# A change to a kernel

A Trainium2 kernel in raw Bass. Each change is traced through the code before it is run; then its result is given, and at the end why.

## The inputs

From the reference program:

~~~python
kernel_name = 'mk_sandwich_d1_jaxref_r4_adb6c4'
~~~

The reference program's inputs, by name, type and shape:

~~~text
L0_attn_hidden_states: float32 [4, 1024, 256]
L0_attn_attention_mask: float32 [4, 256]
L0_attn_rel_embeddings: float32 [128, 256]
L0_attn_Wq: float32 [256, 256]
L0_attn_bq: float32 [256]
L0_attn_Wk: float32 [256, 256]
L0_attn_bk: float32 [256]
L0_attn_Wv: float32 [256, 256]
L0_attn_bv: float32 [256]
L0_attn_Wo: float32 [256, 256]
L0_attn_bo: float32 [256]
L0_attn_ln_scale: float32 [256]
L0_attn_ln_bias: float32 [256]
L0_ffn_W1: float32 [8, 256, 1024]
L0_ffn_b1: float32 [8, 1024]
L0_ffn_W2: float32 [8, 1024, 256]
L0_ffn_b2: float32 [8, 256]
L0_ffn_Wr: float32 [256, 8]
L0_ffn_br: float32 [8]
~~~

## The kernel

This version passes the check below. Parts that the changes do not touch are left out, as marked.

~~~python
from contextlib import ExitStack
import numpy as np
import concourse.bass as bass
from concourse import mybir
from concourse.alu_op_type import AluOpType as ALU
F32 = mybir.dt.float32
BF16 = mybir.dt.bfloat16
I32 = mybir.dt.int32
U32 = mybir.dt.uint32
ACT = mybir.ActivationFunctionType
AX = mybir.AxisListType
P = 128
B, S, D = 4, 1024, 256
TOK = B * S
NT = TOK // P
H, DH = 16, 16
N = B * H
QT = S // P
SPAN = 64
NBUCKET = 2 * SPAN
MAX_REL = 128
SCALE = float(1.0 / np.sqrt(np.float32(DH * 3)))
E, HID = 8, 1024
ET = NT + E - 1
W3 = 3 * P
BAND = 2 * P - 1
PARTS = 3
# ... lines 28 to 35 stand in the diff
ROUND = float(1.5 * 2 ** 23)
def buckets():
    rel = np.arange(-(S - 1), S)
    mid = SPAN // 2
    a = np.where((rel < mid) & (rel > -mid), mid - 1, np.abs(rel))
    ratio = np.log((a / mid).astype(np.float32)) / np.float32(np.log(np.float32((MAX_REL - 1) / mid)))
    far = np.ceil(ratio * np.float32(mid - 1)) + mid
    return rel, np.where(a <= mid, a, far * np.sign(rel)).astype(np.int64)
def constants():
# ... lines 45 to 49 left out
    for r in range(P, S):
        assert (c2p(r), p2c(r), c2p(-r), p2c(-r)) == (right, right, left, left)
    pick = np.zeros((2, NBUCKET, 2 * P), np.float32)
    for v in range(BAND):
        for tab, r, table in ((0, P - 1 - v, c2p), (1, v - (P - 1), p2c)):
            pick[tab, table(r), v] += 1
            pick[tab, right, v] -= 1
# ... lines 57 to 59 left out
    masks = np.zeros((P, 5, P), np.float32)
    masks[:, 0] = m > k
    masks[:, 1] = m < k
    masks[:, 2] = k < m
    masks[:, 3] = 1.0
    masks[:, 4] = k == m
    fold = np.zeros((P, DH), np.float32)
    fold[np.arange(P), np.arange(P) % 32 % DH] = np.arange(P) % 32 < DH
    side = np.zeros((P, 2, 8), np.float32)
    side[np.arange(P), :, np.arange(P) // DH] = 1.0
    steps = np.zeros((P, ET + 8 + P + NT), np.float32)
    steps[:, :ET + 8 + P] = np.concatenate([np.arange(ET), np.arange(8), np.arange(P)])
    steps[:, ET + 8 + P:] = np.arange(NT)[None, :] * P + np.arange(P)[:, None] + 1
    sel = np.zeros((P, E), np.float32)
    for j in range(4):
        sel[32 * j:32 * j + E] = 1.0 - np.eye(E)
    return dict(c_pick=pick, c_masks=masks, c_fold=fold, c_side=side, c_steps=steps, c_sel=sel)
def build(nc, x, Wq, bq, Wk, bk, Wv, bv, Wo, bo, rel_emb, ln_s, ln_b, W1, b1, W2, b2, Wr, br,
          c_pick, c_masks, c_fold, c_side, c_steps, c_sel, out):
    ctx = ExitStack()
    with ctx:
        sem = Rack(lambda name: ctx.enter_context(nc.semaphore(name)))
# ... lines 82 to 88 stand in the diff
        skew_d = dram("skew_d", [2 * P * 2 * QT * 2 * P + 2 * P])
        posT_d = dram("posT_d", [P, 2 * 2 * 8])
        ctx_d = dram("ctx_d", [N, P, 2 * P])
        share_d = dram("share_d", [N, S])
        rows_d = dram("rows_d", [TOK, 2 * D])
        bias_d, total_d = dram("bias_d", [E, HID]), dram("total_d", [E, D])
        spread(nc, sem, Wk, bk, rel_emb, c_pick, c_masks, c_side, pick_d, posT_d)
        spent = sem.spend()
        project(nc, sem, spent, x, Wq, bq, Wk, bk, Wv, bv, bo, c_masks, posT_d, xn_d, split_d, far_d, v_d)
        sem.take_back(spent)
        spent = sem.spend()
        attend(nc, sem, spent, c_masks, split_d, far_d, v_d, pick_d, skew_d, ctx_d)
# ... lines 101 to 105 left out
        mix(nc, sem, spent, x, xn_d, ctx_d, share_d, Wo, ln_s, ln_b, Wr, br, b1, W2, b2, c_masks, c_steps, c_sel, rows_d, bias_d,
            total_d, w2_all, idx_in, idx_out, expert)
        sem.take_back(spent)
        experts(nc, sem, W1, c_masks, bias_d, total_d, rows_d, w2_all, idx_in, idx_out, expert, out)
# ... lines 110 to 113 left out
        semaphore = self.free.pop() if self.free else self.new(name)
# ... lines 115 to 121 left out
def view(t, offset, dims):
    return bass.AP(tensor=t, offset=offset, ap=dims)
class Stages:
    def __init__(self, semaphore, *names):
        self.sem, self.names = semaphore, names
    def after(self, step, name):
        return step * len(self.names) + (self.names.index(name) + 2)
    def before(self, step):
        return step * len(self.names) + 1
def spread(nc, sem, Wk, bk, rel_emb, c_pick, c_masks, c_side, pick_d, posT_d):
    with ExitStack() as ctx:
        def sb(name, shape, dt=F32):
            return ctx.enter_context(nc.sbuf_tensor("s_" + name, shape, dt))
# ... lines 135 to 139 left out
        masks = sb("masks", [P, 5, P])
# ... lines 141 to 148 left out
        part = sb("part", [P, PARTS, 2, 2, 2 * P], BF16)
# ... lines 150 to 155 left out
        def _(sp):
            loads = [(wk[:, :, :], Wk.rearrange("(k p) n -> p k n", p=P)),
                     (bk_row[:, :], bk.rearrange("(a n) -> a n", a=1)),
                     (pick[:, 0, :], c_pick[0, :, :]), (pick[:, 1, :], c_pick[1, :, :]),
                     (masks[:, :, :], c_masks), (side[:, :, :], c_side), (rel[:, :], rel_emb)]
            assert len(loads) == 7
            for dst, src in loads:
                sp.dma_start(dst, src, allow_slow_non_contiguous=True).then_inc(loaded, 16)
# ... lines 164 to 171 stand in the diff
                                         part[:, n, tab, c, :]).then_inc(stored, 16)
            sp.dma_start(posT_d[:, :], far_w[:, :, :, :].rearrange("p c h s -> p (c h s)")).then_inc(stored, 16)
            sp.wait_ge(stored, 16 * (4 * TERMS + 1))
        @block.tensor
        def _(pe):
            pe.wait_ge(loaded, 16 * 7)
            ident = masks[:, 4, :]
            for c in range(2):
# ... lines 180 to 184 left out
            nc.tensor.matmul(pos_ps[:, :], masks[0:1, 3, :], bk_row[:, :], start=False, stop=True).then_inc(pe_made, 1)
            pe.wait_ge(act_made, 2)
            for c in range(2):
                nc.tensor.transpose(posT_ps[:, c, :], pos[:, c * P:(c + 1) * P], ident)
                for tab in range(2):
                    last = nc.tensor.matmul(pick_ps[:, tab, c, :], pos[:, c * P:(c + 1) * P], pick[:, tab, :],
# ... lines 191 to 193 left out
        def _(act):
# ... lines 195 to 200 left out
            for tab in range(2):
                last = nc.scalar.copy(pick32[:, tab, :, :], pick_ps[:, tab, :, :])
            last.then_inc(act_made, 1)
            act.wait_ge(act_made, 4)
            nc.scalar.copy(part[:, 0, :, :, :], pick32[:, :, :, :]).then_inc(act_made, 1)
            act.wait_ge(dve_made, 2)
            nc.scalar.copy(part[:, 1, :, :, :], rest[:, :, :, :]).then_inc(act_made, 1)
        @block.vector
        def _(dve):
# ... lines 210 to 216 left out
            nc.vector.tensor_tensor(rest[:, :, :, :], pick32[:, :, :, :], part[:, 0, :, :, :], ALU.subtract).then_inc(dve_made, 1)
            dve.wait_ge(act_made, 6)
            nc.vector.tensor_tensor(part[:, 2, :, :, :], rest[:, :, :, :], part[:, 1, :, :, :], ALU.subtract).then_inc(dve_made, 1)
def project(nc, sem, spent, x, Wq, bq, Wk, bk, Wv, bv, bo, c_masks, posT_d, xn_d, split_d, far_d, v_d):
    G = 512
    GT = G // P
    NG = TOK // G
    XB, NB = 4, 3
    with ExitStack() as ctx:
        def sb(name, shape, dt=F32):
            return ctx.enter_context(nc.sbuf_tensor("p_" + name, shape, dt))
# ... lines 228 to 232 left out
        masks = sb("masks", [P, 5, P])
# ... lines 234 to 243 left out
        part = [sb(f"part{i}", [P, PARTS, 4, G], BF16) for i in range(2)]
        far_rest = sb("far_rest", [P, G])
        far_part = [sb(f"far_part{i}", [P, PARTS, G], BF16) for i in range(2)]
# ... lines 247 to 262 left out
        def live(g):
            return 0 <= g < NG
        block = ctx.enter_context(nc.Block())
        @block.sync
        def _(sp):
            def load(g):
                if g >= XB:
                    sp.wait_ge(xn_made, GT * (g - XB + 1))
                sp.dma_start(xt[g % XB][:, :, :], view(x.tensor, g * G * D, [[D, P], [P * D, GT], [1, D]])
# ... lines 272 to 275 left out
            loads = [(masks[:, :, :], c_masks),
# ... lines 277 to 281 left out
                     (bv_b[:, :], view(bv.tensor, 0, [[0, P], [1, D]])),
                     (bo_b[:, :], view(bo.tensor, 0, [[0, P], [1, D]]))]
            assert len(loads) == 8
            for dst, src in loads:
                sp.dma_start(dst, src, allow_slow_non_contiguous=True).then_inc(loaded, 16)
# ... lines 287 to 290 left out
            for s in range(-2, NG + 1):
                g = s + 2
                if live(g):
                    sp.wait_ge(xnb_made, g + 1)
                    sp.dma_start(view(xn_d, g * G * D, [[D, P], [P * D, GT], [1, D]]), xnb[g % 2][:, :, :]
                                 ).then_inc(xn_out[g % 2], 16)
                    if live(g + XB):
                        load(g + XB)
                g = s - 1
                if live(g):
# ... lines 301 to 310 stand in the diff
                        at = (m // 2 * N + b * H + m % 2 * 8) * 2 * PARTS * S + half * G
                        sp.dma_start(view(far_d, at, [[PARTS * S, 16], [S, PARTS], [1, G]]),
                                     far_part[g % 2][32 * m:32 * m + 16, :, :]).then_inc(far_out[g % 2], 16)
                g = s
                if live(g):
                    sp.wait_ge(v_kept, g + 1)
                    sp.dma_start(view(v_d, g * G * VROW, [[VROW, P], [P * VROW, GT], [1, VROW]]), v32[g % 2][:, :, :]
                                 ).then_inc(v_out[g % 2], 16)
# ... lines 319 to 324 left out
        def _(dve):
# ... lines 326 to 328 left out
            for s in range(-3, NG + 1):
                g = s + 2
                if live(g):
# ... lines 332 to 337 left out
                if live(g):
# ... lines 339 to 344 left out
                    nc.vector.tensor_tensor(part[g % 2][:, 2, :, :], rest[:, :, :], part[g % 2][:, 1, :, :], ALU.subtract
# ... lines 346 to 350 left out
                if live(g):
# ... lines 352 to 362 left out
                if live(g):
# ... lines 364 to 369 left out
                    nc.vector.tensor_tensor(v32[g % 2][:, :, 0:H * VDIM].rearrange("p t (h e) -> p t h e", e=VDIM)[:, :, :, 0:DH],
                                            v_ps[:, :, :].rearrange("p t (h e) -> p t h e", e=DH),
                                            bv_b[:, :].rearrange("p (h e) -> p h e", e=DH).unsqueeze(1).to_broadcast([P, GT, H, DH]),
# ... lines 373 to 376 left out
                    nc.vector.tensor_tensor(rest[:, :, :], qk32[g % 2][:, :, :], part[g % 2][:, 0, :, :], ALU.subtract
                                            ).then_inc(rest_made, 1)
        @block.scalar
        def _(act):
# ... lines 381 to 398 left out
            for s in range(-2, NG + 1):
                ahead, g, back = s + 2, s, s - 1
                if live(ahead):
                    root_of(ahead)
                if live(g):
# ... lines 404 to 406 left out
                if live(back):
# ... lines 408 to 411 left out
                if live(g):
                    keep_qk(g, 1)
                if live(ahead):
                    normal(ahead, 0)
                    normal(ahead, 1)
                if live(g):
                    keep_qk(g, 2)
                if live(back):
                    act.wait_ge(rest_made, back + 1)
                    nc.scalar.copy(part[back % 2][:, 1, :, :], rest[:, :, :]).then_inc(mid_made, 1)
                if live(g):
                    keep_qk(g, 3)
                if live(ahead):
                    normal(ahead, 2)
                    normal(ahead, 3)
                if live(back):
                    act.wait_ge(far_rest_made, back + 1)
                    nc.scalar.copy(far_part[back % 2][:, 1, :], far_rest[:, :]).then_inc(far_mid_made, 1)
                if live(s + 1):
# ... lines 431 to 434 left out
                if live(g):
# ... lines 436 to 438 left out
                    nc.scalar.copy(part[g % 2][:, 0, :, :], qk32[g % 2][:, :, :]).then_inc(hi_made, 1)
        @block.tensor
        def _(pe):
            def turn(g):
# ... lines 443 to 445 left out
                for t in range(GT):
                    for k in range(2):
                        last = nc.tensor.transpose(xT_ps[:, k, t * P:(t + 1) * P], xn[g % NB][:, t, k * P:(k + 1) * P],
                                                   masks[:, 4, :])
# ... lines 450 to 479 left out
        def _(pool):
            pool.wait_ge(loaded, 16 * 9)
            for g in range(NG):
                pool.wait_ge(xn_made, GT * (g + 1))
                if g >= 2:
                    pool.wait_ge(xn_out[g % 2], 16 * (g // 2))
                nc.gpsimd.tensor_tensor(xnb[g % 2][:, :, :], xn[g % NB][:, :, :],
                                        bo_b[:, :].unsqueeze(1).to_broadcast([P, GT, D]), ALU.add).then_inc(xnb_made, 1)
def attend(nc, sem, spent, c_masks, split_d, far_d, v_d, pick_d, skew_d, ctx_d):
# ... lines 489 to 495 stand in the diff
    SPOT = 2 * P
    TABLE = QT * SPOT
    PITCH = 2 * TABLE
    PIECES = ((0, 3), (3, QT))
    EDGES = ((0, 3), (3, QT - 1))
    TS = N * QT
    COLUMNS = [([0], [1, 2, 3], [4, 5, 6, 7]), ([0, 1], [2, 3], [4, 5, 6, 7]), ([1, 2], [3, 4], [0], [5, 6, 7]),
               ([2, 3], [4, 5], [0, 1], [6, 7]), ([3, 4], [5, 6], [0, 1, 2], [7]), ([4, 5], [6, 7], [0, 1, 2, 3]),
               ([5, 6], [7], [0], [1, 2, 3, 4]), ([6, 7], [0, 1], [2, 3, 4, 5])]
    with ExitStack() as ctx:
        def sb(name, shape, dt=F32):
            return ctx.enter_context(nc.sbuf_tensor("t_" + name, shape, dt))
        def ps(name, shape):
# ... lines 509 to 515 stand in the diff
        table = sb("table", [P, 2, 2, 4, SPOT])
        side = [sb(f"side{i}", [P, 2, QT]) for i in range(2)]
        near = [sb(f"near{i}", [P, 2, QT, W3]) for i in range(2)]
        band = [sb(f"band{i}", [P, QT, W3]) for i in range(2)]
        most, peak = sb("most", [P, 2, 2]), sb("peak", [P, 2, 2])
        top = [sb(f"top{i}", [P, QT]) for i in range(2)]
        top_rest = sb("top_rest", [P, 2, QT])
        top_part = [sb(f"top_part{i}", [P, PARTS, QT], BF16) for i in range(2)]
        topT = [sb(f"topT{i}", [PARTS * QT, P], BF16) for i in range(2)]
        probsT = [sb(f"probsT{i}", [P, S]) for i in range(3)]
        made = [sb(f"made{i}", [P, 2 * P]) for i in range(2)]
        scores_ps = [ps(f"scores{i}", [P, S]) for i in range(2)]
# ... lines 528 to 534 stand in the diff
        skew_out = [[sem(f"t_skew_out{i}{h}") for h in range(2)] for i in range(2)]
        skew_in = [[sem(f"t_skew_in{i}{h}") for h in range(2)] for i in range(2)]
        ctx_out = [sem(f"t_ctx_out{i}") for i in range(2)]
        table_made, table_kept = sem("t_table_made"), sem("t_table_kept")
        side_kept, edge_made, near_made = sem("t_side_kept"), sem("t_edge_made"), sem("t_near_made")
        scored, seen, peaked, leveled = sem("t_scored"), sem("t_seen"), sem("t_peaked"), sem("t_leveled")
        split_made, top_turned, top_kept = sem("t_split_made"), sem("t_top_turned"), sem("t_top_kept")
        flipped, expd, summed, sum_kept = sem("t_flipped"), sem("t_expd"), sem("t_summed"), sem("t_sum_kept")
        def live(s):
            return 0 <= s < TS
        def band_of(t):
            return max(t - 1, 0), min(t + 2, QT)
# ... lines 547 to 576 stand in the diff
                    sp.wait_ge(seen, (n - 2) * QT + 4 * h + 4)
                sp.wait_ge(skew_out[n % 2][h], 16 * (n // 2 + 1))
                lo, hi = PIECES[h]
                for tab in range(2):
                    sp.dma_start(near[n % 2][:, tab, lo:hi, P:W3],
                                 view(skew_d, n % 2 * (P * PITCH) + tab * TABLE + lo * SPOT + P,
                                      [[PITCH - 1, P], [SPOT, hi - lo], [1, SPOT]])).then_inc(skew_in[n % 2][h], 16)
            def store(n):
                sp.wait_ge(sum_kept, n + 1)
                sp.dma_start(view(ctx_d, n * (P * 2 * P), [[2 * P, P], [1, 2 * P]]), made[n % 2][:, :]
# ... lines 587 to 611 stand in the diff
                    load_vals(0)
                if u % BATCH == 4 and u // BATCH + 1 < B:
# ... lines 614 to 621 stand in the diff
        def _(pe):
            ident = masks[:, 4, :]
            def make_table(x):
                n, u = x // QT, x % QT
                i = n % BUFS
                if u == 0:
                    pe.wait_ge(hats_in[i], 16 * HATS * (n // BUFS + 1))
                if x >= 1:
                    pe.wait_ge(table_kept, x)
                if x >= AHEAD and x % QT == 2:
                    pe.wait_ge(top_kept, (x - AHEAD) // QT)
                nc.tensor.matmul(table_ps[:, 0, :], quest[i][0:KROWS, u * P:(u + 1) * P], rows[:, n % H, 0, :],
                                 start=True, stop=False)
                nc.tensor.matmul(table_ps[:, 1, :], after[i][0:KROWS, u * P:(u + 1) * P], rows[:, n % H, 1, :],
                                 start=False, stop=True).then_inc(table_made, 1)
            def score(s):
                n, t = s // QT, s % QT
# ... lines 639 to 644 stand in the diff
                    keys = after[i] if piece[0] <= t else before[i]
                    nc.tensor.matmul(out[:, at:at + size], quest[i][0:XROWS, t * P:(t + 1) * P],
                                     keys[0:XROWS, piece[0] * P:piece[0] * P + size],
                                     start=at % 512 == 0, stop=(at >= 512 and at + size == S), skip_group_check=True)
                    at += size
                pe.wait_ge(near_made, n * 2 + (1 if t < 3 else 2))
                lo, hi = band_of(t)
                for j in range(lo, hi):
# ... lines 653 to 656 left out
            def flip(s, half):
                n, j = s // QT, s % QT
                i, out = n % BUFS, flip_ps[half]
                if j == 0 and half == 0:
                    pe.wait_ge(top_in[i], 16 * (n // BUFS + 1))
                if s >= 1:
                    pe.wait_ge(expd, 2 * s - 1 + half)
                lo, hi = 4 * half, 4 * half + 4
                first = True
                for keys, a, z in ((before[i], lo, min(hi, j - 1)), (after[i], max(lo, j + 2), hi)):
                    if z > a:
                        last = nc.tensor.matmul(out[:, (a - lo) * P:(z - lo) * P], keys[:, j * P:(j + 1) * P],
                                                quest[i][:, a * P:z * P], start=first, stop=False, skip_group_check=True)
                        first = False
                ready = n * QT + min(j + 2, QT)
                pe.wait_ge(leveled, ready)
                for t in range(max(lo, j - 1), min(hi, j + 2)):
                    at = (j - band_of(t)[0]) * P
                    last = nc.tensor.matmul(out[:, (t - lo) * P:(t - lo + 1) * P], band[n % 2][:, t, at:at + P], ident,
# ... lines 676 to 686 left out
                for g in range(4):
                    last = nc.tensor.matmul(sum_ps[32 * g:32 * g + 32, 0:2 * P], vals[b % 2][:, j, h * VDIM:h * VDIM + 32],
                                            probsT[s % 3][:, g * 2 * P:(g + 1) * 2 * P],
                                            start=(j == 0), stop=(j == QT - 1), skip_group_check=True)
                last.then_inc(summed, 1)
            def turn_top(n):
                pe.wait_ge(split_made, 5 * (n + 1))
                pe.wait_ge(table_kept, min(n * QT + QT + AHEAD + 2, TS))
# ... lines 695 to 704 stand in the diff
                    flip(back, 0)
                if live(s + AHEAD):
                    make_table(s + AHEAD)
                if live(back):
                    flip(back, 1)
                if live(s):
                    score(s)
                if live(back - 1):
                    weigh(back - 1)
                if s > QT and s % QT == 1 and s // QT <= N:
                    turn_top(s // QT - 1)
        @block.vector
        def _(dve):
            def look(s):
# ... lines 719 to 721 left out
                at = (lo - t + 1) * P
                out = scores_ps[c]
                dve.wait_ge(scored, s + 1)
                nc.vector.tensor_reduce(most[:, c, 1:2], out[:, wide:S], AX.X, ALU.max)
# ... lines 726 to 728 left out
                nc.vector.tensor_tensor_reduce(band[n % 2][:, t, 0:wide], out[:, 0:wide],
                                               near[n % 2][:, 0, t, at:at + wide], 1.0, -3.0e38, ALU.add, ALU.max,
# ... lines 731 to 734 left out
                    dve.wait_ge(split_made, 5 * (n - 1))
                nc.vector.tensor_scalar(peak[:, c, :], most[:, c, :], 1.0, None, ALU.mult, ALU.max,
                                        accum_out=top[n % 2][:, t:t + 1]).then_inc(peaked, 1)
            def level(s):
                n, t = s // QT, s % QT
                lo, hi = band_of(t)
                wide = (hi - lo) * P
                dve.wait_ge(peaked, s + 1)
# ... lines 743 to 752 stand in the diff
                    level(s - 1)
            level(TS - 1)
        @block.scalar
        def _(act):
            def keep_table(x):
                n, u = x // QT, x % QT
                h = u // 4
                act.wait_ge(table_made, x + 1)
                if u % 4 == 0 and n >= 1:
                    act.wait_ge(skew_out[(n - 1) % 2][h], 16 * ((n - 1) // 2 + 1))
                    act.wait_ge(side_kept, (n - 1) * 2 + h + 1)
                nc.scalar.copy(table[:, h, :, u % 4, :], table_ps[:, :, :]).then_inc(table_kept, 1)
            def exponent(s, half):
                act.wait_ge(flipped, 2 * s + half + 1)
                if s >= 3 and half == 0:
                    act.wait_ge(summed, s - 2)
                nc.scalar.activation(probsT[s % 3][:, half * 512:(half + 1) * 512], flip_ps[half][:, :], ACT.Exp,
                                     scale=SCALE).then_inc(expd, 1)
            def keep_top(n):
                act.wait_ge(top_turned, n + 1)
                if n >= 2:
                    act.wait_ge(top_in[(n - 2) % BUFS], 16 * ((n - 2) // BUFS + 1))
                nc.scalar.copy(topT[n % 2][:, :], table_ps[0:PARTS * QT, 0, 0:P]).then_inc(top_kept, 1)
                act.wait_ge(top_kept, n + 1)
                nc.scalar.dma_start(quest[n % BUFS][MROW:ROWS, :], topT[n % 2][:, :]).then_inc(top_in[n % BUFS], 16)
            def keep_sum(n):
                act.wait_ge(summed, QT * (n + 1))
# ... lines 780 to 785 stand in the diff
                    exponent(back, 0)
                if live(s + AHEAD):
# ... lines 788 to 793 stand in the diff
                    keep_top(s // QT - 1)
        @block.gpsimd
        def _(pool):
            def keep_side(n, h):
                pool.wait_ge(table_kept, n * QT + 4 * h + 4)
                if n >= 2:
                    pool.wait_ge(edge_made, (n - 2) * 10 + (5 if h == 0 else 10))
                nc.gpsimd.tensor_copy(side[n % 2][:, :, 4 * h:4 * h + 4], table[:, h, :, :, BAND]).then_inc(side_kept, 1)
            def edge(n, h, step):
# ... lines 803 to 805 left out
                many = hi - lo
                tail = near[i][:, :, lo:hi, 2 * P:W3]
                head = near[i][:, :, lo + 1:hi + 1, 0:P]
                above = masks[:, 0, :].unsqueeze(1).to_broadcast([P, many, P])
                if step == 0:
                    pool.wait_ge(skew_in[i][h], 16 * 2 * (n // 2 + 1))
                    nc.gpsimd.tensor_tensor(head[:, 0, :, :], tail[:, 0, :, :], above, ALU.mult).then_inc(edge_made, 1)
                elif step == 1:
                    pool.wait_ge(side_kept, n * 2 + h + 1)
                    nc.gpsimd.tensor_tensor(head[:, 1, :, :], tail[:, 1, :, :],
                                            side[i][:, 1, lo + 1:hi + 1].unsqueeze(2).to_broadcast([P, many, P]),
                                            ALU.subtract).then_inc(edge_made, 1)
                elif step == 2:
                    pool.wait_ge(edge_made, done + 1)
                    nc.gpsimd.tensor_tensor(tail[:, 0, :, :], tail[:, 0, :, :],
                                            side[i][:, 0, lo:hi].unsqueeze(2).to_broadcast([P, many, P]),
                                            ALU.subtract).then_inc(edge_made, 1)
                elif step == 3:
                    pool.wait_ge(edge_made, done + 2)
                    nc.gpsimd.tensor_tensor(head[:, 1, :, :], head[:, 1, :, :], above, ALU.mult).then_inc(edge_made, 1)
                else:
                    pool.wait_ge(edge_made, done + 3)
                    nc.gpsimd.tensor_tensor(tail, tail, masks[:, 1, :].unsqueeze(1).unsqueeze(1).to_broadcast([P, 2, many, P]),
# ... lines 829 to 831 left out
            def split_top(n):
# ... lines 833 to 839 left out
                                        ).then_inc(split_made, 1)
                pool.wait_ge(split_made, done + 2)
                nc.gpsimd.tensor_copy(top_part[i][:, 1, :], top_rest[:, 0, :]).then_inc(split_made, 1)
                pool.wait_ge(split_made, done + 3)
                nc.gpsimd.tensor_tensor(top_rest[:, 1, :], top_rest[:, 0, :], top_part[i][:, 1, :], ALU.subtract
                                        ).then_inc(split_made, 1)
                pool.wait_ge(split_made, done + 4)
# ... lines 847 to 852 stand in the diff
                if t == 0 and 0 <= u + 1 < N:
                    keep_side(u + 1, 1)
                if t == 4 and 0 <= u + 2 < N:
                    keep_side(u + 2, 0)
                for at, h, of in steps:
                    n = (s - at) // QT + 1
                    if (s - at) % QT == 0 and 0 <= n < N:
                        for step in of:
                            edge(n, h, step)
                if live(s) and t == QT - 1:
                    split_top(u)
def mix(nc, sem, spent, x, xn_d, ctx_d, share_d, Wo, ln_s, ln_b, Wr, br, b1, W2, b2, c_masks, c_steps, c_sel, rows_d, bias_d,
        total_d, w2_all, idx_in, idx_out, expert_i):
    G = 2
    NG = NT // G
    LAG = 2
    BUFS, XBUFS = 4, 6
    KC = HID // P
    HOTS = 8
    with ExitStack() as ctx:
        def sb(name, shape, dt=F32):
            return ctx.enter_context(nc.sbuf_tensor("m_" + name, shape, dt))
# ... lines 875 to 878 left out
        masks, steps = sb("masks", [P, 5, P]), sb("steps", [P, ET + 8 + P + NT])
# ... lines 880 to 902 left out
        const_in, const_out, r1_made = sem("m_const_in"), sem("m_const_out"), sem("m_r1_made")
# ... lines 904 to 917 left out
        logits, rank, first = sb("logits", [P, NT, E]), sb("rank", [P, E]), sb("first", [P, NT, E])
# ... lines 919 to 930 left out
        def rows_of(tensor, g, wide=1, part=0):
            return view(tensor, g * G * P * wide * D + part * D, [[wide * D, P], [P * wide * D, G], [1, D]])
        def norms_at(s):
            live = [i for i in range(3) if 0 <= s - LAG * i < NG]
            return live[0], live[-1] + 1
# ... lines 936 to 939 left out
        def _(sp):
            def row(src, n):
                return view(src.tensor, 0, [[0, P], [1, n]])
            def load(g):
# ... lines 944 to 946 left out
                for k in range(2):
                    n = g // 4 * H + k * 8
                    sp.dma_start(heads[i][:, k, :], view(ctx_d, n * (P * 2 * P) + g % 4 * (32 * 2 * P),
                                                         [[P * 2 * P, 8], [2 * P, DH], [1, 2 * P]])).then_inc(heads_in[i], 16)
# ... lines 951 to 954 left out
                for k in range(2):
                    n = g // 4 * H + k * 8
                    sp.dma_start(share[i][:, k, :], view(share_d, n * S + g % 4 * (2 * P), [[S, 8], [0, DH], [1, 2 * P]])
# ... lines 958 to 964 left out
            sp.dma_start(totals[:, :], view(ctx_d, 16 * 2 * P, [[64 * 2 * P, P], [32 * 2 * P, 2], [1, 2 * P]])
# ... lines 966 to 968 left out
            loads = [(masks[:, :, :], c_masks), (wo[:, :, :], Wo.rearrange("(k p) n -> p k n", p=P)),
# ... lines 970 to 973 left out
            for dst, src in loads:
                sp.dma_start(dst, src, allow_slow_non_contiguous=True).then_inc(loaded, 16)
            for g in range(BUFS):
                load(g)
            for dst, src in [(b1_sb[:, :, :], b1.rearrange("e (c p) -> p e c", p=P)), (b2_sb[:, :], b2),
                             (sel[:, :], c_sel)]:
                sp.dma_start(dst, src, allow_slow_non_contiguous=True).then_inc(const_in, 16)
            for s in range(STEPS + 1):
# ... lines 982 to 984 left out
                if s == E:
                    sp.wait_ge(const_in, 48)
                    sp.dma_start(view(bias_d, 0, [[KC, P], [P * KC, E], [1, KC]]), b1_sb[:, :, :]
# ... lines 988 to 1005 left out
        def _(dve):
# ... lines 1007 to 1028 left out
            for s in range(STEPS):
                if s == E:
                    dve.wait_ge(const_in, 48)
# ... lines 1032 to 1035 left out
                for i in reversed(range(lo, hi)):
                    g = s - LAG * i
                    dve.wait_ge((y1_made, y4_made, x2_made)[i], g + 1)
                    src = (y1, y4, x2)[i][g % BUFS]
                    for t in range(G):
                        last = nc.vector.bn_stats(stats[:, c, i, t, :], src[:, t, :])
# ... lines 1042 to 1064 left out
            link(nc.vector.tensor_tensor(logits[:, :, :], logit_ps[:, 0:NT * E].rearrange("p (t e) -> p t e", e=E),
                                         br_b[:, :].unsqueeze(1).to_broadcast([P, NT, E]), ALU.add))
            link(nc.vector.tensor_reduce(peak[0][:, :], logits[:, :, :], AX.X, ALU.max))
            link(nc.vector.tensor_tensor(first[:, :, :], logits[:, :, :],
                                         peak[0][:, :].unsqueeze(2).to_broadcast([P, NT, E]), ALU.is_equal))
            link(nc.vector.tensor_tensor(chosen[:, :, :], first[:, :, :],
                                         rank[:, :].unsqueeze(1).to_broadcast([P, NT, E]), ALU.mult))
            link(nc.vector.tensor_reduce(peak[1][:, :], chosen[:, :, :], AX.X, ALU.max))
            assert count[0] == 5
            link(nc.vector.tensor_tensor(hot[:, :, :], chosen[:, :, :],
                                         peak[1][:, :].unsqueeze(2).to_broadcast([P, NT, E]), ALU.is_equal))
            dve.wait_ge(sorted_pe, 1)
            link(nc.vector.tensor_copy(counts[:, :, :], count_ps.rearrange("p (t e) -> p t e", e=E)))
            src, k = counts, 0
            d = 1
            while d < NT:
                dst = scan[k % 2]
                nc.vector.tensor_copy(dst[:, 0:d, :], src[:, 0:d, :])
                link(nc.vector.tensor_tensor(dst[:, d:NT, :], src[:, d:NT, :], src[:, 0:NT - d, :], ALU.add))
                src, k, d = dst, k + 1, 2 * d
            upto = src
# ... lines 1086 to 1088 left out
            src, k, d = tiles, 0, 1
            while d < E:
                dst = ends[k % 2]
                nc.vector.tensor_copy(dst[:, 0:d], src[:, 0:d])
                link(nc.vector.tensor_tensor(dst[:, d:E], src[:, d:E], src[:, 0:E - d], ALU.add))
                src, k, d = dst, k + 1, 2 * d
            end = src
            nc.vector.tensor_tensor(behind[:, :, :], steps[:, 0:ET].unsqueeze(2).to_broadcast([P, ET, E]),
                                    end[:, :].unsqueeze(1).to_broadcast([P, ET, E]), ALU.is_ge)
# ... lines 1098 to 1104 left out
            link(nc.vector.tensor_tensor(places[:, :, :], chosen[:, :, :],
                                         tiles[:, :].unsqueeze(1).to_broadcast([P, NT, E]), ALU.add))
# ... lines 1107 to 1112 left out
            for k in range(NT // HOTS):
# ... lines 1114 to 1116 left out
                link(nc.vector.tensor_tensor(tile_hot[i][:, :, :], steps[:, 0:ET].unsqueeze(1).to_broadcast([P, HOTS, ET]),
                                             tile[:, a:z].unsqueeze(2).to_broadcast([P, HOTS, ET]), ALU.is_equal))
                nc.vector.tensor_tensor(token_hot[i][:, :, :], tile_hot[i][:, :, :],
                                        steps[:, ET + 8 + P + a:ET + 8 + P + z].unsqueeze(2).to_broadcast([P, HOTS, ET]),
                                        ALU.mult).then_inc(hot_made, 1)
                nc.vector.tensor_tensor(lane_hot[i][:, :, :],
                                        steps[:, ET + 8:ET + 8 + P].unsqueeze(1).to_broadcast([P, HOTS, P]),
                                        lane[:, a:z].unsqueeze(2).to_broadcast([P, HOTS, P]), ALU.is_equal
# ... lines 1125 to 1133 left out
        def _(act):
# ... lines 1135 to 1139 left out
            for s in range(STEPS):
# ... lines 1141 to 1154 left out
                for i in range(lo, hi):
                    g = s - LAG * i
                    src, dst = ((y1, y4), (y4, y5), (x2, xf))[i]
# ... lines 1158 to 1162 left out
                    for t in range(G):
                        last = nc.scalar.activation(dst[g % BUFS][:, t, :], src[g % BUFS][:, t, :], ACT.Identity,
# ... lines 1165 to 1173 left out
        def _(pe):
            ident = masks[:, 4, :]
# ... lines 1176 to 1193 left out
            def route(g):
                pe.wait_ge(xfT_made, g + 1)
                for t in range(G):
                    at = (g * G + t) * E
                    for k in range(2):
                        last = nc.tensor.matmul(logit_ps[:, at:at + E], xfT[g % 2][:, k, t * P:(t + 1) * P],
                                                wr[:, k, :], start=(k == 0), stop=(k == 1))
                last.then_inc(logit_made, 1)
            def constant_rows(half):
                if half == 0:
                    pe.wait_ge(r1_made, E)
                pe.wait_ge(w2_in[half], 16 * 4)
                for c in range(KC):
                    for j in range(4):
                        e = 4 * half + j
                        last = nc.tensor.matmul(const_ps[32 * j:32 * j + 32, 0:D], r1[:, e, c, :], w2_all[:, e * KC + c, :],
                                                start=(half == 0 and c == 0), stop=(half == 1 and c == KC - 1),
# ... lines 1211 to 1226 left out
            nc.tensor.matmul(const_ps[0:E, D:2 * D], masks[0:E, 3, 0:E], b2_sb[:, :], start=False, stop=True
# ... lines 1228 to 1230 left out
            nc.tensor.matmul(before_ps, masks[:, 2, :], hot2, start=True, stop=True)
            nc.tensor.matmul(count_ps, masks[:, 3, :], hot2, start=True, stop=True).then_inc(sorted_pe, 1)
# ... lines 1233 to 1241 left out
        def _(pool):
            def wide(row):
                return row[:, :].unsqueeze(1).to_broadcast([P, G, D])
# ... lines 1245 to 1262 left out
def experts(nc, sem, W1, c_masks, bias_d, total_d, rows_d, w2_all, idx_in, idx_out, expert, out):
    KC = HID // P
    HALF = KC // 2
    WB, RB, YB = 3, 6, 3
    with ExitStack() as ctx:
        def sb(name, shape, dt=F32):
            return ctx.enter_context(nc.sbuf_tensor("e_" + name, shape, dt))
        def ps(name, shape):
            return ctx.enter_context(nc.psum_tensor("e_" + name, shape, F32))
        masks = sb("masks", [P, 5, P])
# ... lines 1273 to 1275 left out
        rows = [sb(f"rows{i}", [P, 2, D]) for i in range(RB)]
# ... lines 1277 to 1286 left out
        rows_in = [sem(f"e_rows_in{i}") for i in range(RB)]
# ... lines 1288 to 1293 left out
        def _(sp):
            for s in range(ET):
# ... lines 1296 to 1299 left out
                sp.dma_start(w1[i][:, 0, :], view(W1.tensor, e * (D * HID), [[HID, P], [1, HID]])).then_inc(w1_in[i], 16)
                if s == 0:
                    sp.dma_start(masks[:, :, :], c_masks).then_inc(loaded, 16)
# ... lines 1303 to 1306 left out
                sp.dma_start(bias[i][:, :], view(bias_d, e * HID, [[KC, P], [1, KC]])).then_inc(w1_in[i], 16)
                sp.dma_start(total[i][:, :], view(total_d, e * D, [[0, P], [1, D]])).then_inc(w1_in[i], 16)
        @block.gpsimd
        def _(pool):
            def gather(s):
                if s >= RB:
                    pool.wait_ge(o_made, s - RB + 1)
                nc.gpsimd.indirect_dma_start(rows[s % RB][:, :, :].rearrange("p a n -> p (a n)"), None, rows_d[:, :],
                                             bass.IndirectOffsetOnAxis(ap=idx_in[:, s:s + 1], axis=0)
                                             ).then_inc(rows_in[s % RB], 16)
            def finish(s):
# ... lines 1318 to 1321 left out
                nc.gpsimd.tensor_tensor(o[i][:, :], z[i][:, :], rows[s % RB][:, 1, :], ALU.add).then_inc(o_made, 1)
# ... lines 1323 to 1335 left out
        def _(act):
# ... lines 1337 to 1341 left out
            def load(s):
                e = act.value_load(expert[0:1, s:s + 1], min_val=0, max_val=E - 1)
                act.dma_start(w1[s % WB][:, 1, :], view(W1.tensor, e * (D * HID) + P * HID, [[HID, P], [1, HID]])
# ... lines 1345 to 1400 left out
        def _(pe):
            def turn(s):
                pe.wait_ge(rows_in[s % RB], 16 * (s // RB + 1))
                if s >= 2:
                    pe.wait_ge(xT_made, s - 1)
                for f in range(2):
                    last = nc.tensor.transpose(turn_ps[s % 2][:, f, :], rows[s % RB][:, 0, f * P:(f + 1) * P],
                                               masks[:, 4, :])
# ... lines 1409 to 1442 left out
def kernel(**inputs):
# ... lines 1444 to 1459 left out
    return r.results[0]["out_0_dram"].reshape(B, S, D)
~~~

## The check

Each version is built for the chip and then run in the instruction-level simulator with its race detector on. The run must end, and the outputs must be finite and agree with the reference within bounds. A version can fail by a data race, a semaphore race, a deadlock, NaN or inf, wrong values, a read of memory that it has not written, or a refusal by the build. The simulator fills memory that was never written with NaN and refuses most reads of bytes that still belong to an earlier tile.

## Change 1, to the kernel above

~~~diff
--- before.py
+++ after.py
@@ -28,8 +28,9 @@
 TERMS = 6
 VDIM = DH + 1
 VROW = (H + 1) * VDIM - 1
-QSLOTS = ((0, 1, 3), (3, 1, 2), (5, 1, 1))
-KSLOTS = ((1, 2, 3), (2, 2, 2), (0, 1, 1))
+QSLOTS = ((0, 1, 5), (2, 3), (4,))
+KSLOTS = ((0, 2, 4), (1, 3), (5,))
+QORDER = (1, 2, 0)
 KROWS = TERMS * DH
 XROWS = KROWS + 9
 EPS, EPS_ATT = 1e-5, 1e-7
@@ -82,7 +83,7 @@
         def dram(name, shape, dt=F32):
             return nc.dram_tensor(name, shape, dt)
         xn_d = dram("xn_d", [TOK, D])
-        split_d = dram("split_d", [2, TERMS, N * DH, S], BF16)
+        split_d = dram("split_d", [2, N, PARTS, DH, S], BF16)
         far_d = dram("far_d", [2, N, 2, PARTS, S], BF16)
         v_d = dram("v_d", [TOK, VROW])
         pick_d = dram("pick_d", [KROWS, H * 4 * P], BF16)
@@ -164,8 +165,8 @@
             sp.wait_ge(dve_made, 3)
             sp.wait_ge(act_made, 6)
             for tab in range(2):
-                for n, (first, step, many) in enumerate((KSLOTS, QSLOTS)[tab]):
-                    for slot in range(first, first + step * many, step):
+                for n, slots in enumerate((KSLOTS, QSLOTS)[tab]):
+                    for slot in slots:
                         for c in range(2):
                             sp.dma_start(view(pick_d, slot * (DH * H * 4 * P) + c * 8 * 4 * P + tab * 2 * P,
                                               [[4 * P, 8], [H * 4 * P, DH], [1, 2 * P]]),
@@ -301,10 +302,10 @@
                     b, half = g // 2, g % 2
                     sp.wait_ge(lo_made, g + 1)
                     for m in range(4):
-                        for n, (first, step, many) in enumerate((QSLOTS, KSLOTS)[m // 2]):
-                            at = ((m // 2 * TERMS + first) * (N * DH) + b * D + m % 2 * P) * S + half * G
-                            sp.dma_start(view(split_d, at, [[S, P], [step * N * DH * S, many], [1, G]]),
-                                         part[g % 2][:, n, m, :].unsqueeze(1).to_broadcast([P, many, G])
+                        for n in range(PARTS):
+                            slot = QORDER[n] if m // 2 == 0 else n
+                            at = ((m // 2 * N + b * H + m % 2 * 8) * PARTS + slot) * DH * S + half * G
+                            sp.dma_start(view(split_d, at, [[PARTS * DH * S, 8], [S, DH], [1, G]]), part[g % 2][:, n, m, :]
                                          ).then_inc(split_out[g % 2], 16)
                     sp.wait_ge(far_lo_made, g + 1)
                     for m in range(4):
@@ -489,7 +490,8 @@
     AHEAD = 2 * QT
     LAG = QT + 5
     BUFS = 6
-    HATS = 6
+    HATS = 10
+    FAR = KROWS + PARTS
     BATCH = H
     MROW = XROWS
     ROWS = XROWS + PARTS
@@ -509,7 +511,7 @@
             return ctx.enter_context(nc.psum_tensor("t_" + name, shape, F32))
         masks = sb("masks", [P, 5, P])
         ident16 = sb("ident16", [P, P], BF16)
-        ones, minus, zeros = (sb(w, [9, S], BF16) for w in ("ones", "minus", "zeros"))
+        ones, after_rows, before_rows = (sb(w, [9, S], BF16) for w in ("ones", "after_rows", "before_rows"))
         quest, after, before = ([sb(f"{w}{i}", [ROWS, S], BF16) for i in range(BUFS)] for w in ("quest", "after", "before"))
         rows = sb("rows", [KROWS, H, 2, 2 * P], BF16)
         vals = [sb(f"vals{i}", [P, QT, VROW]) for i in range(2)]
@@ -528,7 +530,9 @@
         flip_ps = [ps(f"flip{i}", [P, S // 2]) for i in range(2)]
         table_ps = ps("table_ps", [P, 2, 2 * P])
         sum_ps = ps("sum_ps", [P, 512])
-        const_in, rows_in, set_up, rows_set = sem("t_const_in"), sem("t_rows_in"), sem("t_set_up"), sem("t_rows_set")
+        const_in, rows_in, set_up = sem("t_const_in"), sem("t_rows_in"), sem("t_set_up")
+        rows_set = [sem(f"t_rows_set{i}") for i in range(BUFS)]
+        before_set, ident_made = sem("t_before_set"), sem("t_ident_made")
         hats_in = [sem(f"t_hats_in{i}") for i in range(BUFS)]
         top_in = [sem(f"t_top_in{i}") for i in range(BUFS)]
         vals_in = [sem(f"t_vals_in{i}") for i in range(2)]
@@ -547,30 +551,29 @@
         block = ctx.enter_context(nc.Block())
         @block.sync
         def _(sp):
-            part, far = N * DH * S, PARTS * S
+            far = PARTS * S
             def load_unit(n):
                 i = n % BUFS
                 if n >= BUFS:
                     sp.wait_ge(flipped, 2 * QT * (n - BUFS + 1))
-                for dst, side_at in ((after[i], TERMS * part), (quest[i], 0), (before[i], TERMS * part)):
-                    sp.dma_start(dst[0:KROWS, :], view(split_d, side_at + n * (DH * S), [[part, TERMS], [S, DH], [1, S]])
-                                 ).then_inc(hats_in[i], 16)
-                for dst, far_at, many in ((quest[i][KROWS:KROWS + 6, :], n * (2 * far), 2 * PARTS),
-                                          (after[i][KROWS + 6:XROWS, :], (N + n) * (2 * far) + far, PARTS),
-                                          (before[i][KROWS + 6:XROWS, :], (N + n) * (2 * far), PARTS)):
+                block_q, block_k = n * (PARTS * DH * S), (N + n) * (PARTS * DH * S)
+                twice, rows16, rows32 = [[0, 2]], [[S, DH], [1, S]], [[S, 2 * DH], [1, S]]
+                for keys in (after[i], before[i]):
+                    sp.dma_start(keys[0:4 * DH, :], view(split_d, block_k, twice + rows32)).then_inc(hats_in[i], 16)
+                    sp.dma_start(keys[4 * DH:KROWS, :], view(split_d, block_k, [[2 * DH * S, 2]] + rows16)).then_inc(hats_in[i], 16)
+                for slot in (1, 2):
+                    sp.dma_start(quest[i][(slot - 1) * 2 * DH:slot * 2 * DH, :],
+                                 view(split_d, block_q + slot * DH * S, twice + rows16)).then_inc(hats_in[i], 16)
+                sp.dma_start(quest[i][4 * DH:KROWS, :], view(split_d, block_q, rows32)).then_inc(hats_in[i], 16)
+                for dst, far_at, many in ((quest[i][FAR:FAR + 6, :], n * (2 * far), 2 * PARTS),
+                                          (after[i][KROWS:FAR, :], (N + n) * (2 * far) + far, PARTS),
+                                          (before[i][KROWS:FAR, :], (N + n) * (2 * far), PARTS)):
                     sp.dma_start(dst, view(far_d, far_at, [[S, many], [1, S]])).then_inc(hats_in[i], 16)
             def load_vals(b):
                 if b >= 2:
                     sp.wait_ge(summed, QT * BATCH * (b - 1))
                 sp.dma_start(vals[b % 2][:, :, :], view(v_d, b * (S * VROW), [[VROW, P], [P * VROW, QT], [1, VROW]])
                              ).then_inc(vals_in[b % 2], 16)
-            def skew_write(n, h):
-                sp.wait_ge(table_kept, n * QT + 4 * h + 4)
-                if n >= 2:
-                    sp.wait_ge(skew_in[n % 2][0], 16 * 2 * (n // 2))
-                    sp.wait_ge(skew_in[n % 2][1], 16 * 2 * (n // 2))
-                sp.dma_start(view(skew_d, n % 2 * (P * PITCH) + h * 4 * SPOT + 1, [[PITCH, P], [TABLE, 2], [1, 4 * SPOT]]),
-                             table[:, h, :, :, :].rearrange("p a u v -> p a (u v)")).then_inc(skew_out[n % 2][h], 16)
             def skew_read(n, h):
                 if n >= 2:
                     sp.wait_ge(scored, (n - 2) * QT + 4 * h + 4)
@@ -587,25 +590,14 @@
                              ).then_inc(ctx_out[n % 2], 16)
             for semaphore in spent:
                 sp.sem_clear(semaphore)
-            sp.dma_start(masks[:, :, :], c_masks).then_inc(const_in, 16)
-            sp.wait_ge(set_up, 3)
-            for i in range(BUFS):
-                sp.dma_start(quest[i][KROWS + 6:XROWS, :], ones[0:3, :]).then_inc(rows_set, 16)
-                sp.dma_start(after[i][MROW:ROWS, :], minus[0:3, :]).then_inc(rows_set, 16)
-                sp.dma_start(before[i][MROW:ROWS, :], minus[0:3, :]).then_inc(rows_set, 16)
-                sp.dma_start(after[i][KROWS:KROWS + 3, :], zeros[0:3, :]).then_inc(rows_set, 16)
-                sp.dma_start(after[i][KROWS + 3:KROWS + 6, :], ones[0:3, :]).then_inc(rows_set, 16)
-                sp.dma_start(before[i][KROWS:KROWS + 3, :], ones[0:3, :]).then_inc(rows_set, 16)
-                sp.dma_start(before[i][KROWS + 3:KROWS + 6, :], zeros[0:3, :]).then_inc(rows_set, 16)
+            sp.dma_start(rows[:, :, :, :].rearrange("p h a v -> p (h a v)"), pick_d[:, :]).then_inc(rows_in, 16)
             for u in range(-4, N + 3):
                 if 0 <= u + 1 < N:
                     skew_read(u + 1, 1)
-                if 0 <= u + 2 < N:
-                    skew_write(u + 2, 0)
                 if 0 <= u + 4 < N:
                     load_unit(u + 4)
                 if u == -4:
-                    sp.dma_start(rows[:, :, :, :].rearrange("p h a v -> p (h a v)"), pick_d[:, :]).then_inc(rows_in, 16)
+                    sp.dma_start(masks[:, :, :], c_masks).then_inc(const_in, 16)
                 if 0 <= u - 2 < N:
                     store(u - 2)
                 if u == -4:
@@ -614,8 +606,6 @@
                     load_vals(u // BATCH + 1)
                 if 0 <= u + 2 < N:
                     skew_read(u + 2, 0)
-                if 0 <= u + 2 < N:
-                    skew_write(u + 2, 1)
             for i in range(2):
                 sp.wait_ge(ctx_out[i], 16 * (N // 2))
         @block.tensor
@@ -639,6 +629,11 @@
                 i, out = n % BUFS, scores_ps[s % 2]
                 if s >= 2:
                     pe.wait_ge(seen, s - 1)
+                if s == 0:
+                    pe.wait_ge(const_in, 16)
+                    pe.wait_ge(ident_made, 1)
+                if t == 0 and n < BUFS:
+                    pe.wait_ge(rows_set[n], 16 * 3)
                 at = 0
                 for piece in COLUMNS[t]:
                     size = len(piece) * P
@@ -695,10 +690,7 @@
                 nc.tensor.matmul(table_ps[0:PARTS * QT, 0, 0:P],
                                  top_part[n % 2][:, :, :].rearrange("p a t -> p (a t)"), ident16[:, :],
                                  start=True, stop=True).then_inc(top_turned, 1)
-            pe.wait_ge(const_in, 16)
             pe.wait_ge(rows_in, 16)
-            pe.wait_ge(rows_set, 16 * 7 * BUFS)
-            pe.wait_ge(set_up, 4)
             for s in range(-AHEAD, TS + LAG + 1):
                 back = s - LAG
                 if live(back):
@@ -743,10 +735,13 @@
                 nc.vector.tensor_scalar(band[n % 2][:, t, 0:wide], band[n % 2][:, t, 0:wide], top[n % 2][:, t:t + 1],
                                         None, ALU.subtract).then_inc(leveled, 1)
             nc.vector.memset(ones[:, :], 1.0).then_inc(set_up, 1)
-            nc.vector.memset(minus[:, :], -1.0).then_inc(set_up, 1)
-            nc.vector.memset(zeros[:, :], 0.0).then_inc(set_up, 1)
+            nc.vector.memset(after_rows[:, :], -1.0).then_inc(set_up, 1)
+            dve.wait_ge(set_up, 2)
+            nc.vector.memset(after_rows[0:6, :], 1.0).then_inc(set_up, 1)
+            dve.wait_ge(set_up, 3)
+            nc.vector.memset(after_rows[0:3, :], 0.0).then_inc(set_up, 1)
             dve.wait_ge(const_in, 16)
-            nc.vector.tensor_copy(ident16[:, :], masks[:, 4, :]).then_inc(set_up, 1)
+            nc.vector.tensor_copy(ident16[:, :], masks[:, 4, :]).then_inc(ident_made, 1)
             for s in range(TS):
                 look(s)
                 if s >= 1:
@@ -780,6 +775,19 @@
                 if n >= 2:
                     act.wait_ge(ctx_out[n % 2], 16 * (n // 2))
                 nc.scalar.copy(made[n % 2][:, :], sum_ps[:, 0:2 * P]).then_inc(sum_kept, 1)
+            def skew_write(n, h):
+                act.wait_ge(table_kept, n * QT + 4 * h + 4)
+                if n >= 2:
+                    act.wait_ge(skew_in[n % 2][0], 16 * 2 * (n // 2))
+                    act.wait_ge(skew_in[n % 2][1], 16 * 2 * (n // 2))
+                nc.scalar.dma_start(view(skew_d, n % 2 * (P * PITCH) + h * 4 * SPOT + 1, [[PITCH, P], [TABLE, 2], [1, 4 * SPOT]]),
+                             table[:, h, :, :, :].rearrange("p a u v -> p a (u v)")).then_inc(skew_out[n % 2][h], 16)
+            act.wait_ge(set_up, 4)
+            act.wait_ge(before_set, 3)
+            for i in range(BUFS):
+                for dst, src in ((quest[i][KROWS:FAR, :], ones[0:3, :]), (after[i][FAR:ROWS, :], after_rows[:, :]),
+                                 (before[i][FAR:ROWS, :], before_rows[:, :])):
+                    nc.scalar.dma_start(dst, src).then_inc(rows_set[i], 16)
             for s in range(-AHEAD, TS + LAG + 1):
                 back = s - LAG
                 if live(back):
@@ -788,6 +796,8 @@
                     keep_table(s + AHEAD)
                 if live(back):
                     exponent(back, 1)
+                if live(s + AHEAD) and s % 4 == 3:
+                    skew_write((s + AHEAD) // QT, s % QT // 4)
                 if live(back - 1) and (back - 1) % QT == QT - 1:
                     keep_sum((back - 1) // QT)
                 if s > QT and s % QT == 1 and s // QT <= N:
@@ -847,6 +857,11 @@
                 nc.gpsimd.tensor_copy(top_part[i][:, 2, :], top_rest[:, 1, :]).then_inc(split_made, 1)
             steps = ((2, 0, (0, 1)), (3, 0, (2,)), (4, 0, (3,)), (5, 0, (4,)),
                      (6, 1, (0, 1)), (7, 1, (2,)), (8, 1, (3,)), (9, 1, (4,)))
+            nc.gpsimd.memset(before_rows[:, :], -1.0).then_inc(before_set, 1)
+            pool.wait_ge(before_set, 1)
+            nc.gpsimd.memset(before_rows[0:6, :], 0.0).then_inc(before_set, 1)
+            pool.wait_ge(before_set, 2)
+            nc.gpsimd.memset(before_rows[0:3, :], 1.0).then_inc(before_set, 1)
             pool.wait_ge(const_in, 16)
             for s in range(-AHEAD, TS):
                 u, t = s // QT, s % QT
~~~

### Trace

1. Hunks in order.
 - Constants: QSLOTS and KSLOTS become explicit slot lists; QORDER is new.
 - `build`: `split_d` becomes [2, N, PARTS, DH, S], holding three parts instead of six terms.
 - `spread`: the store loop walks the slot lists.
 - `project`: one store per (m, n) into the new layout, on `split_out`.
 - `attend` constants: HATS 6 to 10; FAR = 99.
 - Tiles: `minus`, `zeros` give way to `after_rows`, `before_rows`, same shapes.
 - Semaphores: `rows_set` becomes six; `before_set`, `ident_made` are new.
 - SP: new `load_unit`; constant-row DMAs and `skew_write` removed; `rows` load moved earlier, `masks` later.
 - PE: start-up waits move into `score`.
 - DVE and Pool: new memsets. ACT: constant-row DMAs and `skew_write`.

2. Do the term pairs survive? Old pairs by slot: q0k2, q0k0, q0k1, q1k0, q1k1, q2k0. New lists give slots 0..5 as q0k0, q0k1, q1k0, q1k1, q2k0, q0k2. The set is the same; only summation order changes. In `spread`, tab 0 takes KSLOTS (multiplied by `quest`) and tab 1 QSLOTS (multiplied by `after`), as the tables need. Store count: 2 tabs × 6 slots × 2 c = 24, matching `16 * (4 * TERMS + 1)`.

3. Does `project` put the parts where `load_unit` looks? Partition p is head p//16, row p%16. The destination `[[PARTS * DH * S, 8], [S, DH], [1, G]]` covers 8 × 16 = 128 rows, starting at head b*16 + m%2*8. The largest block is (64+63)*3+2, the last of 2*64*3. For q, `QORDER` sends parts 0, 1, 2 to stored slots 1, 2, 0; k keeps its order. There are still 4 × 3 = 12 stores per g on `split_out`, so its unseen waits keep their count. A two-dim SBUF source against a three-dim DRAM view is also the form of `spread`'s stores, so the shapes count out alike.

4. `load_unit`, unit 0. Keys [0:64] from `[[0, 2], [S, 32], [1, S]]` give k0, k1, k0, k1. Keys [64:96] with step 2*DH*S give k0, k2. Together: k0 k1 k0 k1 k0 k2, exactly KSLOTS. Quest slot 1 twice gives q0 q0 in rows 0..31; slot 2 twice gives q1 q1 in rows 32..63; rows 64..95 from stored slots 0, 1 give q2 q0. That is QSLOTS. The zero step is on a source, which the Trainium skill's DMA page permits: a source may repeat. Destinations name each row once. Increments: 4 + 2 + 1 + 3 = 10 = HATS, so PE's `16 * HATS * (n // BUFS + 1)` means every load landed.

5. Rows 96..107. Quest: 96..98 ones, 99..104 far of q, 105..107 from `keep_top`. After: 96..98 far of k, 99..107 from `after_rows` = 0,0,0,1,1,1,-1,-1,-1. Before: 99..107 from `before_rows` = 1,1,1,0,0,0,-1,-1,-1. Old after had zeros then ones against q's far rows, and old before the reverse; ones met k's far rows; minus met the top rows. All pairings hold. `score` stops at XROWS = 105, so unset top rows are not read there.

6. Who writes the constants before the first read? DVE: `ones` (set_up 1), all -1 (2), a wait for 2, rows 0:6 to 1 (3), a wait for 3, rows 0:3 to 0 (4). Pool does likewise on `before_set` to 3. ACT waits `set_up, 4` and `before_set, 3` before its DMAs. Each same-engine overwrite has a wait. All memsets start at partition 0 and write SBUF. No memset sits behind `const_in`, so these two waits of ACT cannot be held by the later `masks` load.

7. PE lost four global waits. `rows_in` stays. `make_table` reads only rows 0..95, covered by `hats_in`; the constant-row DMAs touch rows 96 and up. Could `ident` be read before `masks` lands? It is first used in or after `score(0)`, which waits `const_in, 16` and `ident_made, 1`; `flip` of step 0 comes 13 steps later, and `turn_top` later still. Constant rows: units 0..5 wait `rows_set[n], 16 * 3` at t = 0, for three DMAs each. Units 6 and up reuse buffers PE has already waited for, and reloads miss rows 99..107 of the keys and 96..98 of quest. This closes.

8. Moved `skew_write`, first trips: s = -13 gives x = 3, n = 0, s%8 = 3, h = 0, and waits table_kept ≥ 4, just supplied by `keep_table(3)`. s = -9 gives h = 1 and waits 8. The last live x = 511 gives n = 63, h = 1. Each (n, h) is written once. The ACT copy is ordered before the DMA by the semaphore wait, not by queue position. `keep_table(8n+4h)` waits for `skew_out` of unit n-1, already issued by ACT, before overwriting that half of `table`.

9. Does the DRAM read still follow both writes? `skew_read(n, 1)` at p = 0 reads from 3*256+128 = 896, which lies in the h = 0 write (1..1024). It waits only for `skew_out[..][1]`, but SP ran `skew_read(n, 0)` one u earlier, with its wait on h = 0. Reuse by unit n waits both `skew_in` at 32*(n//2), meaning both reads of n-2. At n = 2 that is 32: two DMAs each.

10. Semaphore race on `skew_in`? `skew_read(n, 0)` may raise index 0 before `skew_write(n, 1)` waits on it. ACT already saw that same threshold in `skew_write(n, 0)`, so the second wait is redundant and decides nothing. `skew_out` for n+2 is issued only after reads of n completed, hence after SP's waits for n; ACT's own wait for n comes at `keep_table` of n+1, earlier in its order.

11. Can ACT now block the loop? `skew_write(n, 0)` sits at s = 8n-13 and needs `skew_read(n-2, 1)`, SP at u = n-3. SP before it needs `store(n-6)` (keep_sum at ACT s = 8n-27), `load_unit(n)` (flip at PE s = 8n-28), `skew_out` of n-2 (ACT s = 8n-25 at latest) and scores through 8n-25. All lie before ACT's position. PE at those steps needs at most table_kept 8n-9; ACT has kept 8n+4. Pool's `keep_side(n-1, 0)`, at 8n-20, waits for edge steps of n-3 and stands behind the first edge steps of n-2, which the same chain supplies before ACT's x = 8n. No cycle appears, in a middle trip or at start, where n < 2 skips the waits.

12. Resources: tile sizes are unchanged; seven more semaphores bring `attend` to about 51, against the 256 on the core, of which some are reserved, with the rest in unseen `Rack` lines. The early `rows` load reads `pick_d`, whose stores `spread` waited for.

13. Weighing: no fault found. The riskiest new access is the ACT-issued skew write over DRAM that SP reads. It is closed by `act.wait_ge(skew_in[n % 2][1], 16 * 2 * (n // 2))` with its twin for index 0, and by SP's retained `skew_out` wait. The forecast is that this version should pass; leftover risk lies in omitted lines.

Verdict before the run: it passes the check (chance of passing: 87 in 100).

### Result

The version passed the check. It also gave the right result on a Trainium2 chip.

## Why change 1 passed

A near version failed with a semaphore race:

~~~text
SemaphoreRace: PE (I-2746) waits for semaphore $101 s_stored >= 48, which can be met by Activation (I-20672) (incremented it to 16), Activation (I-20673) (incremented it to 32), Activation (I-20674) (incremented it to 48) and also by Activation (I-20687) (incremented it to 256), Activation (I-20688) (incremented it to 272), Activation (I-20689) (incremented it to 288): on hardware the wait may pass after either.
~~~

From that version to this one:

~~~diff
--- before.py
+++ after.py
@@ -531,5 +531,6 @@
         table_ps = ps("table_ps", [P, 2, 2 * P])
         sum_ps = ps("sum_ps", [P, 512])
-        const_in, rows_in, set_up, rows_set = sem("t_const_in"), sem("t_rows_in"), sem("t_set_up"), sem("t_rows_set")
+        const_in, rows_in, set_up = sem("t_const_in"), sem("t_rows_in"), sem("t_set_up")
+        rows_set = [sem(f"t_rows_set{i}") for i in range(BUFS)]
         before_set, ident_made = sem("t_before_set"), sem("t_ident_made")
         hats_in = [sem(f"t_hats_in{i}") for i in range(BUFS)]
@@ -633,5 +634,5 @@
                     pe.wait_ge(ident_made, 1)
                 if t == 0 and n < BUFS:
-                    pe.wait_ge(rows_set, 16 * 3 * (n + 1))
+                    pe.wait_ge(rows_set[n], 16 * 3)
                 at = 0
                 for piece in COLUMNS[t]:
@@ -787,5 +788,5 @@
                 for dst, src in ((quest[i][KROWS:FAR, :], ones[0:3, :]), (after[i][FAR:ROWS, :], after_rows[:, :]),
                                  (before[i][FAR:ROWS, :], before_rows[:, :])):
-                    nc.scalar.dma_start(dst, src).then_inc(rows_set, 16)
+                    nc.scalar.dma_start(dst, src).then_inc(rows_set[i], 16)
             for s in range(-AHEAD, TS + LAG + 1):
                 back = s - LAG
~~~

The easiest place to break is the moved start-up of the constant rows. PE dropped `pe.wait_ge(rows_set, 16 * 7 * BUFS)`, which waited for every such DMA, and now waits buffer by buffer in `score`.

ACT issues three DMAs per buffer, 18 in all. The near version counted them on one semaphore with `pe.wait_ge(rows_set, 16 * 3 * (n + 1))`. Its message shows the wait for 48 met by I-20672 to I-20674, and also by I-20687 to I-20689, which reached 288 = 18 × 16. The ids fit the first and last buffers' three DMAs (likely). The name `s_stored` is likely a semaphore recycled by `self.free.pop()`.

The rule is in the Trainium skill's DMA page: completion is not FIFO per issuing engine, and DMAs in flight that share a semaphore can fill each other's count. So 48 did not prove buffer 0's rows had landed.

Here `rows_set = [sem(f"t_rows_set{i}") for i in range(BUFS)]` with `pe.wait_ge(rows_set[n], 16 * 3)` makes each wait the full total of its own semaphore. The old wait for all 42 DMAs was safe for the same reason. The near version was not run on a chip as far as shown.

The trace in hindsight. The forecast was right. Step 7 decided it: `rows_set[n], 16 * 3` with three DMAs each, 3 × 16 = 48, the semaphore's whole total. It did not say why six semaphores are needed, and step 13 put the greatest risk in the skew write instead, so the hazard of a shared count went unnamed.

Two side remarks of step 7 are false, though the forecast does not rest on them. PE lost three start-up waits, not four: `const_in`, `rows_set` and `set_up` go, and `rows_in` stays. The first `turn_top` comes at s = 9, before the first `flip` at s = 13, not later still; both follow `score(0)`, so `ident` and `ident16` are still covered. These recounts agree: 24 + 1 stores in `spread`, 10 loads for `HATS`, x = 3 at s = -13, and 51 semaphores in `attend`. Step 12 left the rest of `Rack` open as unseen, and step 3 left the `split_out` waits unseen; the pass settles both for this build and check.

To carry over. When one wait for all start-up DMAs is split into waits for part of them, check for each wait that every increment of its semaphore that it does not count is ordered after the wait or after the increments that it counts; a full total leaves no such increment. Issue order on one queue does not make a partial count safe.
